# A change to a kernel

A Trainium2 kernel in raw Bass for eight cores. Each change is traced through the code before it is run; then its result is given, and at the end why.

## The inputs

From the reference program:

~~~python
kernel_name = 'mk_metaformer_d1_conv_nhwc512_r4_8652d1'
~~~

The reference program's inputs, by name, type and shape, before any split over the cores:

~~~text
x: float32 [32, 56, 56, 128]
L0_conv_w1: float32 [1, 1, 128, 64]
L0_conv_g1: float32 [64]
L0_conv_b1: float32 [64]
L0_conv_m1: float32 [64]
L0_conv_v1: float32 [64]
L0_conv_w2: float32 [3, 3, 2, 64]
L0_conv_g2: float32 [64]
L0_conv_b2: float32 [64]
L0_conv_m2: float32 [64]
L0_conv_v2: float32 [64]
L0_conv_w3: float32 [1, 1, 64, 128]
L0_conv_g3: float32 [128]
L0_conv_b3: float32 [128]
L0_conv_m3: float32 [128]
L0_conv_v3: float32 [128]
L0_ffn_Wa: float32 [3, 40, 40]
L0_ffn_ba: float32 [3, 40]
L0_ffn_Ws: float32 [3, 40, 40]
L0_ffn_bs: float32 [3, 40]
~~~

## The kernel

This version passes the check below. Parts that the changes do not touch are left out, as marked.

~~~python
from contextlib import ExitStack
import numpy as np
import concourse.bass as bass
from concourse import mybir
F32 = mybir.dt.float32
BF16 = mybir.dt.bfloat16
ALU = mybir.AluOpType
ACT = mybir.ActivationFunctionType
AX_X = mybir.AxisListType.X
P = 128
CORES = 8
BATCH_ALL, HEIGHT, WIDTH, C = 32, 56, 56, 128
BATCH = BATCH_ALL // CORES
CM = 64
HALF = CM // 2
PAIRS = BATCH // 2
NJ, NQ = 7, 8
NPAIR = (NJ + 1) // 2
NK, NO = 4, 2
RING = HEIGHT // (NK * NO)
GROUPS = PAIRS * RING
NT = NJ * P
NH = NT // NO
WPAD = 2
WROW = NJ * NQ * 2
WSLOT = WPAD + WROW
WLEN = RING * NK * WSLOT + 2 * WPAD
WIN_ROWS = (1, 2, 0, 3)
GE = 40
UNITS = 3
U0 = GE + 1
U1 = GE + 2
FW = 32
FB = UNITS * FW
NB = 3
NOUT = 6
H1_COL = (0, 3 * P, 2 * P)
YROWS = 32
YSTEP = 11
NIBBLE = 16
BN_EPS = 0.001
LN1_EPS, LN2_EPS = 1e-6, 1e-5
ROUND = float(2 ** 23)
BIG = float(2 ** 100)
F_NIB, F_HI, F_MID, F_LO, F_ONE, F_OFF = 0, 9, 15, 19, 21, 24
BEHIND = 5
ACT_TILES, ACT_FIRST, FIRST = 3, 2, 5
LAST_FREE = 3
FIRST_TILES = 4
WARM = 8
KEEP_WARM = 5
STEPS = GROUPS + 12
FILLED, FEATURED, DRAINS, LAST_ROWS, LAST_CONV = 6, 9, 14, 17, 19
N_VAR = 1
N_LN = N_VAR + 4
N_RS = 3
N_FEAT = 17
F_READ = 5
N_PICK = 2
N_POST = 8
K_ID, K_W16, K_IOTA, K_EPS, K_NHALF, K_PART = 0, 128, 176, 192, 206, 207
K_END = K_PART + 3
E_BN = K_END
E_W1 = E_BN + 4 * 4
EARLY = E_W1 + CM
L_V2 = 0
L_W3 = L_V2 + 2 * 3 * 2 * HALF
L_L0 = L_W3 + C
L_L1 = L_L0 + 2 * 2 * U0
L_L2 = L_L1 + 2 * UNITS * U1
LATE = L_L2 + (2 * NB - 1) * YROWS
def build(nc, x, early, late, out):
    ctx = ExitStack()
    with ctx:
        def sb(name, shape, dt=F32):
            return ctx.enter_context(nc.sbuf_tensor(name, shape, dt))
        def sem(name):
            return ctx.enter_context(nc.semaphore(name))
        early_sb = sb("early_sb", [P, EARLY])
        late_sb = sb("late_sb", [P, LATE])
        kc = early_sb[:, 0:K_END]
        bn_sb = early_sb[:, E_BN:E_W1].rearrange("p (n s) -> p n s", s=4)
        w1_sb = early_sb[:, E_W1:EARLY]
        v2_sb = late_sb[:, L_V2:L_W3].rearrange("p (h d m) -> p h d m", h=2, d=3)
        w3_raw = late_sb[:, L_W3:L_L0]
        l0_raw = late_sb[0:FB, L_L0:L_L1]
        l1_sb = late_sb[0:UNITS * U0, L_L1:L_L2].rearrange("p (s n) -> p s n", s=2)
        l2_sb = late_sb[0:UNITS * U1, L_L2:LATE].rearrange("p (b n) -> p b n", n=YROWS)
# ... lines 89 to 99 left out
        ident = kc[:, K_ID:K_ID + P]
        first_hit = kc[:, K_W16:K_W16 + 3 * NIBBLE]
        iota1 = kc[:, K_IOTA:K_IOTA + NIBBLE]
        eps = kc[:, K_EPS:K_EPS + 2 * NJ]
        neg_half = kc[:, K_NHALF:K_NHALF + 1]
# ... lines 105 to 123 left out
        flags = sb("flags", [P, NJ, 64], BF16)
        hits = sb("hits", [P, NJ, 3 * NIBBLE], BF16)
        first_bf = sb("first_bf", [P, 3 * NIBBLE], BF16)
        best = sb("best", [P, NJ, 3])
        some = sb("some", [P, NJ, 3])
# ... lines 129 to 133 left out
        yt_sb = sb("yt_sb", [NB * YROWS, P])
        both = sb("both", [P, 2, NJ, 3, 2])
        ysel = sb("ysel", [P, 2, NJ, 3])
        yclip = sb("yclip", [P, 2, NJ, 3])
        active = sb("active", [P, 2, NJ])
        yround = sb("yround", [P, 2, NJ, 2])
        target = sb("target", [P, 2, NJ, 2])
        hot = sb("hot", [P, 2, NJ, 2, NIBBLE])
        pt = ctx.enter_context(nc.psum_tensor("pt", [P, 1024], F32))
        p3 = ctx.enter_context(nc.psum_tensor("p3", [P, 1024], F32))
        p1 = ctx.enter_context(nc.psum_tensor("p1", [P, 512], F32))
        p2 = ctx.enter_context(nc.psum_tensor("p2", [P, 512], F32))
        ph0 = ctx.enter_context(nc.psum_tensor("ph0", [P, 512], F32))
        pm = ctx.enter_context(nc.psum_tensor("pm", [P, 512], F32))
        pyt = p1[0:NB * YROWS, 0:P]
        py = pt[:, NT:NT + NB * YROWS]
# ... lines 150 to 185 left out
        z_act_ready = sem("z_act_ready")
        pick_steps = sem("pick_steps")
        post_steps = [sem(f"post_steps{n}") for n in range(2)]
        BN3_DIAG = 3
        CONV3_SETUP = BN3_DIAG + 1 + 2 * NO
        N_SETUP = CONV3_SETUP + 9 + UNITS + 2
        N_BN = 5
        N_CLEARED = 7
        BN_SCALE1, BN_SCALE2, BN_SCALE3 = 0, 2, 3
        def at(g, count, stage, *part):
            if 0 <= g < count:
                stage(g, *part)
        def act_tiles(g):
            return ACT_FIRST if 1 <= g < FIRST else ACT_TILES
        def feature_rows(g):
            return (p2 if g >= GROUPS - LAST_FREE else ph0)[0:FB, 0:NB * P // 2].bitcast(BF16)
        def layer0_bank(g, c):
            if c == 2 and g == GROUPS - 1:
                return p3[:, 0:512]
            return p3[:, 512:1024] if c == 1 and g >= GROUPS - LAST_FREE else ph0
        def layer1_rows(g, c):
            if g == GROUPS - 1:
                bank, first, n = ((p2, 2 * P, 2 * P), (pm, 2 * P, 2 * P), (ph0, 0, P))[c]
            else:
                bank, first, n = ((p1, 0, 2 * P), (pm, 2 * P, 2 * P), (pm, P, P))[c]
            return bank[0:UNITS * U1, first:first + n]
        with nc.Block() as block:
            @block.sync
            def _(sp):
                def load(g):
                    pair, v = divmod(g, RING)
                    if g >= RING:
                        sp.wait_ge(x1_steps, 2 * (g - RING + 1))
                    if g == 0:
                        sp.dma_start(x_sb[:, v, 0:FIRST_TILES].rearrange("p j c -> p (j c)"), x[g, :, 0:C * FIRST_TILES]).then_inc(x_begun, 16)
                        sp.dma_start(x_sb[:, v, FIRST_TILES:NJ].rearrange("p j c -> p (j c)"), x[g, :, C * FIRST_TILES:NT]).then_inc(x_loaded[v], 16)
                        return
                    if g == 1:
                        sp.wait_ge(x_begun, 16)
                    elif g < 5:
                        sp.wait_ge(x_loaded[g - 2], 16)
                    if g == 4:
                        sp.dma_start(late_sb[:], late).then_inc(late_loaded, 16)
                    sp.dma_start(x_sb[:, v].rearrange("p j c -> p (j c)"), x[g]).then_inc(x_loaded[v], 16)
                def copy_rows(g):
                    pair, v = divmod(g, RING)
                    sp.wait_ge(win_ready, 2 * g + 2)
                    k = NK * v
                    n = NK - 1 if v == RING - 1 else NK
                    sp.dma_start(win[CM:CM + HALF, :, WSLOT * (k + 1):WSLOT * (k + 1 + n)],
                                 win[HALF:CM, :, WSLOT * k:WSLOT * (k + n)]).then_inc(rows_copied[v], 16)
                    n = 1 if v == 0 else 0
                    sp.dma_start(win[CM + HALF:P, :, WSLOT * (k - 1 + n):WSLOT * (k + NK - 1)],
                                 win[0:HALF, :, WSLOT * (k + n):WSLOT * (k + NK)]).then_inc(rows_copied[v], 16)
                def store(g):
                    pair, v = divmod(g, RING)
                    sp.wait_ge(post_steps[g % 2], N_POST * (g // 2 + 1))
                    sp.dma_start(out[g], o_sb[:, v].rearrange("p j c -> p (j c)")).then_inc(out_stored[v], 16)
                for step in range(STEPS):
                    if step < FILLED:
                        at(step, GROUPS, load)
                        at(step - 4, GROUPS, copy_rows)
                    elif step < DRAINS:
                        at(step - 4, GROUPS, copy_rows)
                        at(step, GROUPS, load)
                        at(step - 11, GROUPS, store)
                    else:
                        at(step - 4, GROUPS, copy_rows)
                        at(step - 11, GROUPS, store)
                for v in range(RING):
                    sp.wait_ge(out_stored[v], 16 * PAIRS)
            @block.tensor
            def _(pe):
                def warm_up(_):
                    for n in range(WARM):
                        nc.tensor.matmul(pm[:].rearrange("p (n c) -> p n c", c=P), ones[:], ones[:, None, :].to_broadcast([P, 4, P]),
                                         start=True, stop=True)
                def keep_warm(_):
                    nc.tensor.matmul(pm[:, 0:2 * P].rearrange("p (n c) -> p n c", c=P), ones[:], ones[:, None, :].to_broadcast([P, 2, P]),
                                     start=True, stop=True)
                pe.wait_ge(rings_cleared, 1)
                warm_up(0)
                pe.wait_ge(early_loaded, 16)
                def spread_conv3(_):
                    pe.wait_ge(setup_steps, BN3_DIAG)
                    nc.tensor.matmul(p3[:, 0:2 * C], ones[:], diag[:], start=True, stop=True).then_inc(bn3_psum, 1)
                def transpose(g):
                    v = g % RING
                    pe.wait_ge(z_ready, g + 1)
                    pe.wait_ge(z_act_ready, g + 1)
                    if g >= 1:
                        pe.wait_ge(zt_ready, g)
                    shown = g - 8
                    if shown >= 0:
                        pe.wait_ge(pick_steps, N_PICK * shown + 1)
                    for j in range(NJ):
                        last = nc.tensor.transpose(pt[:, P * j:P * j + P], z_sb[:, v, j], ident)
                    last.then_inc(zt_psum, 1)
                def conv1(g):
# ... lines 285 to 288 left out
                    if g >= 6:
                        pe.wait_ge(h1_ready, 2 * (g - 6) + 1)
                    shown = min(g - 7, GROUPS - 1)
                    if shown >= 0:
                        pe.wait_ge(yt_ready, shown + 1)
# ... lines 294 to 322 left out
                def conv3(g):
                    v = g % RING
                    pe.wait_ge(h2_ready, 2 * (g + 1))
                    if g == 0:
                        pe.wait_ge(setup_steps, CONV3_SETUP)
                    if g >= 1:
                        pe.wait_ge(x1_steps, 2 * g - 1)
                    for j in range(NJ):
                        for o in range(NO):
                            last = nc.tensor.matmul(p3[CM * o:CM * o + CM, P * j:P * j + P], h2_sb[:, j, o], w3_sb[:, o],
                                                    start=True, stop=True)
                    last.then_inc(c3_psum, 1)
# ... lines 335 to 347 left out
                def cols(c):
                    return (0, 2 * P) if c < 2 else (2 * P, P)
# ... lines 350 to 365 left out
                def layer1(g, c):
                    if c == 0 and 1 <= g < GROUPS - 1:
                        pe.wait_ge(yt_ready, g)
                    if c == (2 if g == GROUPS - 1 else 1) and g >= 1:
                        pe.wait_ge(h1_ready, 2 * g)
                    pe.wait_ge(h0_ready, 3 * g + c + 1)
                    lo, n = cols(c)
                    for p in range(2):
                        last = nc.tensor.matmul(layer1_rows(g, c), l1_sb[:, p], h0_sb[:, c, n * p:n * p + n],
                                                start=(p == 0), stop=(p == 1))
                    last.then_inc(h1_psum, 1)
# ... lines 377 to 402 left out
                def outputs(g):
                    v = g % RING
                    pe.wait_ge(yt_ready, g + 1)
                    if g >= 1:
                        pe.wait_ge(pick_steps, N_PICK * (g - 1) + 1)
                    t = min(g + 7, GROUPS - 1)
                    if t >= 0:
                        pe.wait_ge(zt_ready, t + 1)
                    nc.tensor.transpose(py, yt_sb[:], ident[0:NB * YROWS, 0:NB * YROWS]).then_inc(y_psum, 1)
                for step in range(STEPS):
# ... lines 413 to 455 left out
                    elif step == LAST_CONV:
# ... lines 457 to 465 left out
                        at(step - 8, GROUPS, layer1, 1)
                    elif step == LAST_CONV + 1:
                        at(step - 8, GROUPS, layer0, 0)
                        at(step - 8, GROUPS, layer0, 1)
# ... lines 470 to 474 left out
                        at(step - 8, GROUPS, layer1, 1)
                    elif step == LAST_CONV + 2:
                        at(step - 8, GROUPS, features)
                        at(step - 9, GROUPS, layer1, 2)
# ... lines 479 to 485 left out
                        at(step - 8, GROUPS, layer1, 1)
                    elif step == LAST_CONV + 3:
                        layer2_last(0)
                        layer2_last(1)
                        at(step - 9, GROUPS, outputs)
            @block.scalar
            def _(act):
# ... lines 493 to 495 left out
                def zt_out(g):
                    v = g % RING
                    act.wait_ge(zt_psum, g + 1)
                    if g >= RING:
                        act.wait_ge(c1_psum, g - RING + 1)
                    nc.scalar.copy(zt_sb[:, v].rearrange("p j t -> p (j t)"), pt[:, 0:NT]).then_inc(zt_ready, 1)
# ... lines 502 to 515 left out
                def h2_out(g):
                    v = g % RING
                    act.wait_ge(c2_psum, g + 1)
                    if g >= 1:
                        act.wait_ge(c3_psum, g)
                    for o in range(NO):
                        rows = slice(CM * o, CM * o + CM)
                        nc.scalar.activation(h2_sb[rows, :, o].rearrange("p j (a k) -> p j a k", k=NK),
                                             p2[rows, 0:NH].rearrange("p (k j a) -> p j a k", k=NK, j=NJ), ACT.Relu,
                                             scale=bn_scale[rows, BN_SCALE2:BN_SCALE2 + 1],
                                             bias=bn_bias[rows, BN_SCALE2:BN_SCALE2 + 1]).then_inc(h2_ready, 1)
                def normalise_act(g, part):
                    v = g % RING
                    if part == 0:
                        act.wait_ge(rs_steps, N_RS * (g + 1))
                        if g >= RING:
                            act.wait_ge(x1_steps, 2 * (g - RING + 1))
                    for j in range(act_tiles(g) - 1) if part == 0 else range(act_tiles(g) - 1, act_tiles(g)):
                        last = nc.scalar.activation(z_sb[:, v, j], x_sb[:, v, j], ACT.Identity,
                                                    scale=rs_sb[:, v, 0, j:j + 1], bias=rs_sb[:, v, 1, j:j + 1])
                    if part == 1:
                        last.then_inc(z_act_ready, 1)
                def ft_out(g):
                    v = g % RING
                    act.wait_ge(ft_psum, g + 1)
                    if g >= 2:
                        act.wait_ge(h0_psum, 3 * (g - 1))
                    nc.scalar.copy(ft_sb[:, g % 2], feature_rows(g)).then_inc(ft_ready, 1)
                def h0_out(g, c):
                    v = g % RING
                    n = 4 * P if c < 2 else 2 * P
                    act.wait_ge(h0_psum, 3 * g + c + 1)
                    if g >= 1:
                        act.wait_ge(h1_psum, 3 * (g - 1) + c + 1)
                    nc.scalar.activation(h0_sb[:, c, 0:n], layer0_bank(g, c)[0:UNITS * U0, 0:n], ACT.Relu).then_inc(h0_ready, 1)
                def h1_out(g, part):
                    if g == GROUPS - 1:
                        bank, first, lo, n = ((p2, 2 * P, 0, 2 * P), (ph0, 0, 2 * P, P), (pm, 2 * P, 3 * P, 2 * P))[part]
                        act.wait_ge(h1_psum, 3 * g + part + 1)
                    else:
                        bank, first, lo, n = ((p1, 0, 0, 2 * P), (pm, P, 2 * P, 3 * P))[part]
                        act.wait_ge(h1_psum, 3 * g + (1, 3)[part])
                    if g >= 1:
                        act.wait_ge(yt_psum, g)
                    nc.scalar.activation(h1_sb[:, lo:lo + n], bank[0:UNITS * U1, first:first + n], ACT.Relu).then_inc(h1_ready, 1)
                def yt_out(g):
                    v = g % RING
                    act.wait_ge(yt_psum, g + 1)
                    if g >= 1:
                        act.wait_ge(y_psum, g)
                    nc.scalar.copy(yt_sb[:], pyt).then_inc(yt_ready, 1)
                def roots(n):
                    w = n % RING
                    act.wait_ge(ln_steps, N_LN * n + N_VAR)
                    nc.scalar.activation(std[:], veps[:, w], ACT.Sqrt).then_inc(std_ready, 1)
                for step in range(STEPS):
# ... lines 572 to 582 left out
                    elif step < LAST_ROWS:
# ... lines 584 to 598 left out
                        if step < LAST_ROWS - 1:
                            at(step - 8, GROUPS, h1_out, 1)
                    elif step < LAST_CONV:
                        at(step - 8, GROUPS, ft_out)
                        at(step - 5, GROUPS, h2_out)
# ... lines 604 to 609 left out
                        at(step - 8, GROUPS, h0_out, 2)
                    elif step == LAST_CONV:
                        at(step - 8, GROUPS, ft_out)
                        at(step - 9, GROUPS, h1_out, 1)
# ... lines 614 to 618 left out
                        at(step - 7, GROUPS, ft_out)
                    elif step == LAST_CONV + 1:
                        at(step - 2, GROUPS + BEHIND, roots)
                        at(step - 8, GROUPS, h0_out, 0)
# ... lines 623 to 626 left out
                        at(step - 8, GROUPS, h0_out, 2)
                    elif step == LAST_CONV + 2:
                        at(step - 8, GROUPS, ft_out)
                        at(step - 9, GROUPS, h1_out, 1)
# ... lines 631 to 636 left out
                        at(step - 8, GROUPS, h1_out, 2)
                    elif step == LAST_CONV + 3:
                        at(step - 9, GROUPS, yt_out)
            @block.gpsimd
            def _(pool):
                nc.gpsimd.memset(ones[:], 1.0).then_inc(rings_cleared, 1)
                pads = win[:, :, WSLOT:-WSLOT - 2 * WPAD].rearrange("p h (k a) -> p h k a", a=WSLOT)[:, :, :, 0:WPAD]
                nc.gpsimd.memset(pads, 0.0).then_inc(rings_cleared, 1)
                nc.gpsimd.memset(win[:, :, 0:WSLOT], 0.0).then_inc(rings_cleared, 1)
                nc.gpsimd.memset(win[:, :, -WSLOT - 2 * WPAD:], 0.0).then_inc(rings_cleared, 1)
                nc.gpsimd.memset(feat[:], 0.0).then_inc(rings_cleared, 1)
                nc.gpsimd.memset(h2_sb[:], 0.0).then_inc(rings_cleared, 1)
                nc.gpsimd.memset(l0_sb[:], 0.0).then_inc(rings_cleared, 1)
                pool.wait_ge(early_loaded, 16)
                gain, shift, mean, var = (bn_sb[:, n] for n in range(4))
                nc.gpsimd.tensor_scalar(bn_tmp[:], var, 1.0, BN_EPS, ALU.mult, ALU.add).then_inc(bn_folded, 1)
                pool.wait_ge(bn_folded, 1)
                nc.gpsimd.tensor_tensor(bn_bias[:], bn_tmp[:], neg_half.to_broadcast([P, 4]), ALU.pow).then_inc(bn_folded, 1)
                pool.wait_ge(bn_folded, 2)
                nc.gpsimd.tensor_tensor(bn_scale[:], bn_bias[:], gain, ALU.mult).then_inc(bn_folded, 1)
                pool.wait_ge(bn_folded, 3)
                nc.gpsimd.tensor_tensor(bn_tmp[:], bn_scale[:], mean, ALU.mult).then_inc(bn_folded, 1)
                pool.wait_ge(bn_folded, 4)
                nc.gpsimd.tensor_tensor(bn_bias[:], shift, bn_tmp[:], ALU.subtract).then_inc(bn_folded, 1)
                def scales(n):
                    w = n % RING
                    pool.wait_ge(ln_steps, N_LN * (n + 1))
                    nc.gpsimd.tensor_scalar(rs_sb[:, w, 3].rearrange("p (n j) -> p n j", n=2), stats[:, w, :, 0:NJ, 1], -1.0, 1.0,
                                            ALU.mult, ALU.mult).then_inc(rs_steps, 1)
                    nc.gpsimd.tensor_scalar(rs_sb[:, w, 2], rs_sb[:, w, 0], 1.0, 1.0, ALU.mult, ALU.add).then_inc(rs_steps, 1)
                    pool.wait_ge(rs_steps, N_RS * n + 1)
                    nc.gpsimd.tensor_tensor(rs_sb[:, w, 1], rs_sb[:, w, 0], rs_sb[:, w, 3], ALU.mult).then_inc(rs_steps, 1)
                def base_pool(g, part):
                    v = g % RING
                    w = (v + BEHIND) % RING
                    if part == 0:
                        pool.wait_ge(rs_steps, N_RS * (g + BEHIND + 1))
                        pool.wait_ge(feat_steps, N_FEAT * g + F_READ)
                    half = NJ // 2
                    for j in range(half) if part == 0 else range(half, NJ):
                        last = nc.gpsimd.tensor_scalar(o_sb[:, v, j], o_sb[:, v, j], rs_sb[:, w, 2, NJ + j:NJ + j + 1],
                                                       rs_sb[:, w, 1, NJ + j:NJ + j + 1], ALU.mult, ALU.add)
                    if part == 1:
                        last.then_inc(base_ready, 1)
                def normalise(g):
                    v = g % RING
                    pool.wait_ge(rs_steps, N_RS * (g + 1))
                    if g >= RING:
                        pool.wait_ge(x1_steps, 2 * (g - RING + 1))
                    pool.nop(nofuse=True)
                    for j in range(act_tiles(g), NJ):
                        last = nc.gpsimd.tensor_scalar(z_sb[:, v, j], x_sb[:, v, j], rs_sb[:, v, 0, j:j + 1],
                                                       rs_sb[:, v, 1, j:j + 1], ALU.mult, ALU.add)
                    last.then_inc(z_ready, 1)
                for step in range(STEPS):
                    if step < FILLED:
                        at(step, GROUPS + BEHIND, scales)
                        at(step, GROUPS, normalise)
                    elif step < DRAINS:
                        at(step - 8, GROUPS, base_pool, 1)
                        at(step, GROUPS + BEHIND, scales)
                        at(step, GROUPS, normalise)
                        at(step - 7, GROUPS, base_pool, 0)
                    elif step == DRAINS:
                        at(step - 8, GROUPS, base_pool, 1)
                        at(step, GROUPS + BEHIND, scales)
                        at(step - 7, GROUPS, base_pool, 0)
                        at(step - 7, GROUPS, base_pool, 1)
                    else:
                        at(step, GROUPS + BEHIND, scales)
                        if step < DRAINS + 3:
                            for part in range(2):
                                base_pool(2 * step - 22, part)
                            for part in range(2):
                                base_pool(2 * step - 21, part)
                        else:
                            at(step - 5, GROUPS, base_pool, 0)
                            at(step - 5, GROUPS, base_pool, 1)
            @block.vector
            def _(dve):
                nc.vector.memset(warm[:], 1.0).then_inc(warm_ready, 1)
                nc.vector.memset(stats[:], 0.0).then_inc(setup_steps, 1)
                dve.wait_ge(setup_steps, 1)
                def fold_conv3(_):
                    dve.wait_ge(bn_folded, N_BN)
                    nc.vector.tensor_scalar(diag[:, 0:C], ident, bn_scale[:, BN_SCALE3:BN_SCALE3 + 1], None, ALU.mult).then_inc(setup_steps, 1)
                    nc.vector.tensor_scalar(diag[:, C:2 * C], ident, bn_bias[:, BN_SCALE3:BN_SCALE3 + 1], None, ALU.mult).then_inc(setup_steps, 1)
                def split_conv3(_):
                    k = BN3_DIAG
                    dve.wait_ge(late_loaded, 16)
                    dve.wait_ge(rings_cleared, N_CLEARED)
                    dve.wait_ge(bn3_psum, 1)
                    nc.vector.tensor_tensor(w3_sb[:], w3_raw[:, None, :].to_broadcast([P, NO, C]),
                                            p3[:, None, 0:C].to_broadcast([P, NO, C]), ALU.mult).then_inc(setup_steps, 1)
                    dve.wait_ge(setup_steps, k + 1)
                    for o in range(NO):
                        row = CM * (1 - o)
                        nc.vector.tensor_copy(w3_sb[row:row + 1, o], p3[row:row + 1, C:2 * C]).then_inc(setup_steps, 1)
                        nc.vector.memset(h2_sb[row:row + 1, :, o], 1.0).then_inc(setup_steps, 1)
                def split_layer0(_):
                    k = CONV3_SETUP
                    nc.vector.tensor_copy(ident_bf[:], ident).then_inc(setup_steps, 1)
                    nc.vector.tensor_copy(first_bf[:], first_hit).then_inc(setup_steps, 1)
                    dve.wait_ge(rings_cleared, N_CLEARED)
                    ones_cols = feat[:].rearrange("p v (t f) -> p v t f", f=FW)[:, :, 0:NJ, F_ONE:F_ONE + 3]
# ... lines 742 to 747 left out
                    dve.wait_ge(setup_steps, k + 4)
                    nc.vector.tensor_tensor(wide[:], src, part[:, 0], ALU.subtract).then_inc(setup_steps, 1)
                    dve.wait_ge(setup_steps, k + 5)
                    nc.vector.tensor_copy(part[:, 1], wide[:]).then_inc(setup_steps, 1)
                    dve.wait_ge(setup_steps, k + 6)
                    nc.vector.tensor_tensor(part[:, 2], wide[:], part[:, 1], ALU.subtract).then_inc(setup_steps, 1)
                    dve.wait_ge(setup_steps, k + 7)
                    nc.vector.tensor_scalar(wide[:], part[:, 0], pick[0], None, ALU.mult).then_inc(setup_steps, 1)
                    dve.wait_ge(setup_steps, k + 8)
                    nc.vector.scalar_tensor_tensor(wide[:], part[:, 1], pick[1], wide[:], ALU.mult, ALU.add).then_inc(setup_steps, 1)
                    dve.wait_ge(setup_steps, k + 9)
                    to = [(FW * t, l0_sb[FW * t:FW * t + FW, 0:2, :, U0 * t:U0 * t + U0].rearrange("p a s n -> p (a s) n"), 0, 4) for t in range(UNITS)]
                    to += [(0, l0_sb[0:FW, 2, :, U0 * a:U0 * a + U0], 2 * a, 2) for a in range(2)]
                    for row, dst, first, n in to:
                        rows, cols = slice(row, row + FW), slice(U0 * first, U0 * (first + n))
                        nc.vector.scalar_tensor_tensor(dst, part[rows, 2, cols].rearrange("p (s n) -> p s n", n=U0), pick[2][rows],
                                                       wide[rows, cols].rearrange("p (s n) -> p s n", n=U0),
                                                       ALU.mult, ALU.add).then_inc(setup_steps, 1)
                def pair_of(tiles, i):
                    if 2 * i + 1 < NJ:
                        return tiles[:, 2 * i:2 * i + 2].rearrange("p t c -> p c t")
                    return tiles[:, 2 * i, :, None].to_broadcast([P, C, 2])
                def stats1(g, i):
                    pair, v = divmod(g, RING)
                    if g == 0 and i == 0:
                        dve.wait_ge(x_begun, 16)
                    if i == (FIRST_TILES // 2 if g == 0 else 0):
                        dve.wait_ge(x_loaded[v], 16 * (pair + 1))
                    last = nc.vector.bn_stats(stats[:, v, 0, 2 * i:2 * i + 2].rearrange("p t s -> p (t s)"), pair_of(x_sb[:, v], i))
                    if i == NPAIR - 1:
                        last.then_inc(stats1_taken, 1)
                def stats2(g, i):
                    v = g % RING
                    if i == 0:
                        dve.wait_ge(x1_steps, 2 * (g + 1))
                    last = nc.vector.bn_stats(stats[:, (v + BEHIND) % RING, 1, 2 * i:2 * i + 2].rearrange("p t s -> p (t s)"),
                                              pair_of(o_sb[:, v], i))
                    if i == NPAIR - 1:
                        last.then_inc(stats2_taken, 1)
                def moments(n):
                    w = n % RING
                    if n == 0:
                        dve.wait_ge(early_loaded, 16)
                    dve.wait_ge(stats1_taken, min(n, GROUPS - 1) + 1)
                    if n >= BEHIND:
                        dve.wait_ge(stats2_taken, n - BEHIND + 1)
                    if n >= RING:
                        dve.wait_ge(z_ready, n - RING + 1)
                        dve.wait_ge(z_act_ready, n - RING + 1)
                    nc.vector.scalar_tensor_tensor(veps[:, w].rearrange("p (n j) -> p n j", n=2), stats[:, w, :, 0:NJ, 2], 1.0 / C,
                                                   eps.rearrange("p (n j) -> p n j", n=2), ALU.mult, ALU.add).then_inc(ln_steps, 1)
                def inverse(n, part):
                    w = n % RING
# ... lines 801 to 810 left out
                    else:
                        dve.wait_ge(ln_steps, k + 3)
                        old = n - RING - BEHIND
                        if old >= 0:
                            dve.wait_ge(base_ready, old + 1)
                        nc.vector.scalar_tensor_tensor(rs_sb[:, w, 0], near_one[:], 1.5, inv[:], ALU.add, ALU.mult).then_inc(ln_steps, 1)
                def residual(g, part):
                    pair, v = divmod(g, RING)
                    z = z_sb[:, v].rearrange("p j c -> p (j c)")
                    if part == 0:
                        dve.wait_ge(c3_psum, g + 1)
                        nc.vector.tensor_tensor(z, p3[:, 0:NT], z, ALU.add).then_inc(x1_steps, 1)
                    else:
                        dve.wait_ge(x1_steps, 2 * g + 1)
                        if g >= RING:
                            dve.wait_ge(out_stored[v], 16 * pair)
                        nc.vector.scalar_tensor_tensor(o_sb[:, v].rearrange("p j c -> p (j c)"), z, 0.0, x_sb[:, v].rearrange("p j c -> p (j c)"),
                                                       ALU.max, ALU.add).then_inc(x1_steps, 1)
                def features(g, part):
                    v = g % RING
# ... lines 831 to 834 left out
                    def spread(ap, n):
                        return ap[:, :, :, None].to_broadcast([P, NJ, ap.shape[2], n])
                    def each(ap, n):
                        return ap[:, :, None].to_broadcast([P, NJ, n])
                    if part == 0:
                        dve.wait_ge(ln_steps, N_LN * (g + BEHIND + 1))
                        nc.vector.tensor_tensor(tvar[:], veps[:, w, NJ:], rs_sb[:, w, 0, NJ:], ALU.mult).then_inc(feat_steps, 1)
                        nc.vector.scalar_tensor_tensor(cen[:], each(stats[:, w, 1, 0:NJ, 1], 2), -1.0, o_sb[:, v, :, 45:47], ALU.mult, ALU.add).then_inc(feat_steps, 1)
                    elif part == 1:
                        dve.wait_ge(feat_steps, k + 1)
                        nc.vector.scalar_tensor_tensor(thr[:], tvar[:], 0.5, stats[:, w, 1, 0:NJ, 1], ALU.mult, ALU.add).then_inc(feat_steps, 1)
                        dve.wait_ge(feat_steps, k + 2)
                        nc.vector.tensor_tensor(yv[:], cen[:], each(rs_sb[:, w, 0, NJ:], 2), ALU.mult).then_inc(feat_steps, 1)
# ... lines 848 to 855 left out
                    elif part == 3:
                        if g == 0:
                            dve.wait_ge(setup_steps, N_SETUP)
                        dve.wait_ge(feat_steps, k + 5)
                        nc.vector.tensor_tensor(hits[:], flags[:, :, NIBBLE:64], first_bf[:, None, :].to_broadcast([P, NJ, 3 * NIBBLE]),
                                                ALU.mult).then_inc(feat_steps, 1)
                        dve.wait_ge(feat_steps, k + 6)
                        nc.vector.tensor_tensor(rest[:], yv[:], f[:, :, F_HI:F_MID:3], ALU.subtract).then_inc(feat_steps, 1)
                        if g >= RING:
                            dve.wait_ge(pick_steps, N_PICK * (g - RING + 1))
                        nc.vector.tensor_tensor(m[:, :, 0], flags[:, :, 0], flags[:, :, 1], ALU.mult).then_inc(feat_steps, 1)
                    elif part == 4:
                        dve.wait_ge(feat_steps, k + 7)
                        nc.vector.tensor_reduce(best[:], hits[:].rearrange("p t (a n) -> p t a n", n=NIBBLE), AX_X, ALU.min).then_inc(feat_steps, 1)
                        dve.wait_ge(feat_steps, k + 8)
                        nc.vector.tensor_copy(f[:, :, F_MID:F_LO].rearrange("p t (a n) -> p t a n", n=2), spread(rest[:], 2)).then_inc(feat_steps, 1)
                        dve.wait_ge(feat_steps, k + 9)
                        nc.vector.tensor_tensor(notadd[:], flags[:, :, 0], m[:, :, 0], ALU.subtract).then_inc(feat_steps, 1)
                    elif part == 5:
                        dve.wait_ge(feat_steps, k + 10)
                        nc.vector.tensor_scalar(some[:], best[:], 0.0, None, ALU.is_lt).then_inc(feat_steps, 1)
                        dve.wait_ge(feat_steps, k + 11)
                        nc.vector.tensor_tensor(f[:, :, F_LO:F_ONE], rest[:], f[:, :, F_MID:F_LO:2], ALU.subtract).then_inc(feat_steps, 1)
                        dve.wait_ge(feat_steps, k + 12)
                        nc.vector.tensor_tensor(m[:, :, 1], notadd[:], flags[:, :, 2], ALU.mult).then_inc(feat_steps, 1)
                    else:
                        dve.wait_ge(feat_steps, k + 13)
                        nc.vector.scalar_tensor_tensor(f[:, :, F_NIB:F_HI].rearrange("p t (a n) -> p t a n", n=3), spread(best[:], 3), float(NIBBLE),
                                                       spread(some[:], 3), ALU.add, ALU.mult).then_inc(feat_steps, 1)
                        dve.wait_ge(feat_steps, k + 15)
                        nc.vector.tensor_scalar(f[:, :, F_OFF:F_OFF + 2], m, -1.0, 1.0, ALU.mult, ALU.add).then_inc(feat_steps, 1)
                def post(g, part):
                    v = g % RING
                    k = N_POST * (g // 2)
                    done = post_steps[g % 2]
                    m = picks[:, v]
                    chosen, on = both[:, g % 2], active[:, g % 2]
                    if part == 0:
                        dve.wait_ge(y_psum, g + 1)
                        nc.vector.tensor_tensor(chosen, py[:, 0:NJ * YSTEP].rearrange("p (t n) -> p t n", n=YSTEP)[:, :, 0:NOUT].rearrange("p t (a s) -> p t a s", s=2),
                                                      m[:, :, None, :].to_broadcast([P, NJ, 3, 2]), ALU.mult).then_inc(pick_steps, 1)
                        nc.vector.tensor_tensor(on, m[:, :, 0], m[:, :, 1], ALU.add).then_inc(pick_steps, 1)
                    elif part == 1:
                        dve.wait_ge(pick_steps, N_PICK * (g + 1))
                        nc.vector.tensor_tensor(ysel[:, g % 2], chosen[:, :, :, 0], chosen[:, :, :, 1], ALU.add).then_inc(done, 1)
                    elif part == 2:
                        dve.wait_ge(done, k + 1)
                        nc.vector.tensor_scalar(yclip[:, g % 2], ysel[:, g % 2], 0.0, float(NIBBLE - 1), ALU.max, ALU.min).then_inc(done, 1)
                    elif part == 3:
                        dve.wait_ge(done, k + 2)
                        nc.vector.tensor_scalar(yround[:, g % 2], yclip[:, g % 2, :, 0:2], ROUND, ROUND, ALU.add, ALU.subtract).then_inc(done, 1)
                    elif part == 4:
                        dve.wait_ge(done, k + 3)
                        nc.vector.scalar_tensor_tensor(target[:, g % 2], yround[:, g % 2], 1.0, on[:, :, None].to_broadcast([P, NJ, 2]),
                                                             ALU.add, ALU.mult).then_inc(done, 1)
                    elif part == 5:
                        dve.wait_ge(done, k + 4)
                        nc.vector.tensor_tensor(hot[:, g % 2], iota1[:, None, None, :].to_broadcast([P, NJ, 2, NIBBLE]),
                                                      target[:, g % 2, :, :, None].to_broadcast([P, NJ, 2, NIBBLE]), ALU.is_equal).then_inc(done, 1)
                    elif part in (6, 7):
                        n, lo = ((0, 32), (1, 36))[part - 6]
                        dve.wait_ge(done, k + part - 1)
                        if part == 6:
                            dve.wait_ge(base_ready, g + 1)
                        o = o_sb[:, v, :, lo:lo + NIBBLE]
                        nc.vector.scalar_tensor_tensor(o, hot[:, g % 2, :, n], 2.0, o, ALU.mult, ALU.add).then_inc(done, 1)
                    else:
                        dve.wait_ge(done, k + 7)
                        o = o_sb[:, v, :, 40]
                        nc.vector.scalar_tensor_tensor(o, yclip[:, g % 2, :, 2], 0.5, o, ALU.is_gt, ALU.add).then_inc(done, 1)
                for step in range(STEPS):
                    if step < FILLED:
# ... lines 928 to 937 left out
                    elif step < FEATURED:
# ... lines 939 to 975 left out
                        at(step - 8, GROUPS, features, 2)
                    elif step < LAST_CONV + 1:
                        at(step - 9, GROUPS, features, 3)
                        at(step - 3, GROUPS + BEHIND, inverse, 0)
# ... lines 980 to 1005 left out
                        at(step - 8, GROUPS, features, 0)
                        at(step - 8, GROUPS, features, 1)
                        at(step - 8, GROUPS, features, 2)
                    elif step == LAST_CONV + 1:
                        at(step - 9, GROUPS, features, 3)
                        at(step - 3, GROUPS + BEHIND, inverse, 0)
                        at(step - 9, GROUPS, features, 4)
                        at(step - 3, GROUPS + BEHIND, inverse, 1)
                        at(step - 9, GROUPS, features, 5)
                        at(step - 3, GROUPS + BEHIND, inverse, 2)
                        at(step - 9, GROUPS, features, 6)
                        at(step - 3, GROUPS + BEHIND, inverse, 3)
                        at(step - 7, GROUPS, residual, 0)
                        at(step - 11, GROUPS, post, 0)
                        at(step - 8, GROUPS, features, 0)
                        at(step - 8, GROUPS, features, 1)
                        at(step - 8, GROUPS, features, 2)
                        at(step - 8, GROUPS, features, 3)
                        at(step - 8, GROUPS, features, 4)
                        at(step - 8, GROUPS, features, 5)
                        at(step - 8, GROUPS, features, 6)
                        at(step - 7, GROUPS, residual, 1)
                        at(step - 7, GROUPS, stats2, 0)
                        at(step - 7, GROUPS, stats2, 1)
                        at(step - 7, GROUPS, stats2, 2)
                        at(step - 7, GROUPS, stats2, 3)
                        at(step - 2, GROUPS + BEHIND, moments)
                        at(step - 12, GROUPS, post, 5)
                        at(step - 12, GROUPS, post, 6)
                        at(step - 12, GROUPS, post, 7)
                    elif step == LAST_CONV + 2:
                        at(step - 3, GROUPS + BEHIND, inverse, 0)
                        at(step - 13, GROUPS, post, 8)
                        at(step - 3, GROUPS + BEHIND, inverse, 1)
                        at(step - 12, GROUPS, post, 1)
                        at(step - 3, GROUPS + BEHIND, inverse, 2)
                        at(step - 12, GROUPS, post, 2)
                        at(step - 3, GROUPS + BEHIND, inverse, 3)
                        at(step - 11, GROUPS, post, 0)
                        at(step - 8, GROUPS, features, 0)
                        at(step - 8, GROUPS, features, 1)
                        at(step - 8, GROUPS, features, 2)
                        at(step - 8, GROUPS, features, 3)
                        at(step - 8, GROUPS, features, 4)
                        at(step - 8, GROUPS, features, 5)
                        at(step - 8, GROUPS, features, 6)
                        at(step - 12, GROUPS, post, 3)
                        at(step - 11, GROUPS, post, 1)
                        at(step - 12, GROUPS, post, 4)
                        at(step - 11, GROUPS, post, 2)
                        at(step - 12, GROUPS, post, 5)
                        at(step - 11, GROUPS, post, 3)
                        at(step - 12, GROUPS, post, 6)
                        at(step - 11, GROUPS, post, 4)
                        at(step - 12, GROUPS, post, 7)
                        at(step - 11, GROUPS, post, 5)
                        at(step - 12, GROUPS, post, 8)
                        at(step - 11, GROUPS, post, 6)
                    elif step == LAST_CONV + 3:
                        at(step - 12, GROUPS, post, 7)
                        at(step - 11, GROUPS, post, 0)
                        at(step - 12, GROUPS, post, 8)
                        at(step - 11, GROUPS, post, 1)
                        at(step - 11, GROUPS, post, 2)
                        at(step - 11, GROUPS, post, 3)
                        at(step - 11, GROUPS, post, 4)
                        at(step - 11, GROUPS, post, 5)
                        at(step - 11, GROUPS, post, 6)
                        at(step - 11, GROUPS, post, 7)
                        at(step - 11, GROUPS, post, 8)
                    else:
                        at(step - 11, GROUPS, post, 0)
                        at(step - 11, GROUPS, post, 1)
                        at(step - 11, GROUPS, post, 2)
                        at(step - 11, GROUPS, post, 3)
                        at(step - 11, GROUPS, post, 4)
                        at(step - 11, GROUPS, post, 5)
                        at(step - 11, GROUPS, post, 6)
                        at(step - 11, GROUPS, post, 7)
                        at(step - 11, GROUPS, post, 8)
def _constants():
    k = np.zeros((P, K_END), np.float32)
    k[:, K_ID:K_ID + P] = np.eye(P)
    k[:, K_W16:K_W16 + 48] = np.tile(np.arange(-16, 0), 3)
    k[:, K_IOTA:K_IOTA + 16] = np.arange(1, 17)
    k[:, K_EPS:K_EPS + NJ] = LN1_EPS
    k[:, K_EPS + NJ:K_EPS + 2 * NJ] = LN2_EPS
    k[:, K_NHALF] = -0.5
    for row, part in _feature_parts():
        for t in range(UNITS):
            k[FW * t + row, K_PART + part] = 1.0
    return k
def _feature_parts():
    rows = [(F_NIB + 3 * a + n, n) for a in range(3) for n in range(3)]
    rows += [(F_HI + 3 * a + n, n) for a in range(2) for n in range(3)]
    rows += [(F_MID + 2 * a + n, n) for a in range(2) for n in range(2)]
    rows += [(F_LO + a, 0) for a in range(2)]
    rows += [(F_ONE + n, n) for n in range(3)]
    rows += [(F_OFF + a, 0) for a in range(2)]
    return rows
def _layer0(W, b):
    out = np.zeros((2, 2, FW, U0), np.float32)
    for pos in range(2):
        for p in range(2):
# ... lines 1110 to 1121 left out
            o[F_OFF + p, GE] = -1.0
    return out
def _place(inputs):
    f = {n.replace("L0_conv_", "").replace("L0_ffn_", ""): np.asarray(a) for n, a in inputs.items()}
    W, bias = (f["Wa"], f["Ws"]), (f["ba"], f["bs"])
    bn = np.zeros((P, 4, 4), np.float32)
    for n, part in enumerate("gbmv"):
        p1, p2, p3 = f[part + "1"], f[part + "2"], f[part + "3"]
        bn[:, n, 0] = np.tile(p1[:HALF], 4)
        bn[:, n, 1] = np.tile(p1[HALF:], 4)
        bn[:, n, 2] = np.tile(p2, 2)
# ... lines 1133 to 1141 left out
    l0 = np.tile(_layer0(W, bias).transpose(2, 0, 1, 3), (UNITS, 1, 1, 1))
# ... lines 1143 to 1149 left out
        def head(t, m, row, which):
            l2[t, :GE, m, row] = W[p][2][which]
            l2[t, GE + p, m, row] = bias[p][2][which]
# ... lines 1153 to 1166 left out
    for first, part in ((0, _constants()), (E_BN, bn), (E_W1, f["w1"].reshape(C, CM))):
        early[:, first:first + part.size // P] = part.reshape(P, -1)
    w3 = np.tile(f["w3"].reshape(CM, C), (NO, 1))
    for first, rows, part in ((L_V2, P, v2), (L_W3, P, w3), (L_L0, FB, l0), (L_L1, UNITS * U0, l1), (L_L2, UNITS * U1, l2)):
        late[:rows, first:first + part.size // rows] = part.reshape(rows, -1)
    return {"early": early, "late": late}
IMAGE_DIMS = (PAIRS, 2, RING, NK, NO, NJ, NQ, C)
GROUP_ORDER = (0, 2, 4, 6, 1, 3, 5, 7)
def _to_groups(images):
    return np.ascontiguousarray(images.reshape(IMAGE_DIMS).transpose(GROUP_ORDER)).reshape(GROUPS, P, NT)
def _from_groups(groups):
    dims = [IMAGE_DIMS[d] for d in GROUP_ORDER]
    return groups.reshape(dims).transpose(np.argsort(GROUP_ORDER)).reshape(BATCH, HEIGHT, WIDTH, C)
def kernel(**inputs):
    import concourse.bacc as bacc
    from concourse.bass_utils import run_bass_kernel_spmd as run
    nc = bacc.Bacc("TRN2", target_bir_lowering=False, num_devices=CORES)
    weights = {f"{n}_dram": a for n, a in _place({n: a for n, a in inputs.items() if n != "x"}).items()}
    x = np.asarray(inputs["x"]).reshape(CORES, BATCH, HEIGHT, WIDTH, C)
    per_core = [{"x_dram": _to_groups(x[core]), **weights} for core in range(CORES)]
    args = [nc.dram_tensor(n, a.shape, mybir.dt.from_np(a.dtype), kind="ExternalInput").ap() for n, a in per_core[0].items()]
    args.append(nc.dram_tensor("out_dram", (GROUPS, P, NT), F32, kind="ExternalOutput").ap())
    build(nc, *args)
    results = run(nc, per_core, core_ids=list(range(CORES))).results
    return np.concatenate([_from_groups(r["out_dram"]) for r in results], axis=0)
~~~

## The check

Each version is built for the chip and then run in the instruction-level simulator with its race detector on. The run must end, and the outputs must be finite and agree with the reference within bounds. A version can fail by a data race, a semaphore race, a deadlock, NaN or inf, wrong values, a read of memory that it has not written, or a refusal by the build. The simulator fills memory that was never written with NaN and refuses most reads of bytes that still belong to an earlier tile. The race detector takes semaphore waits and drains, with what follows from them, as order. Queue order serves between TensorE's matmuls and transposes, except in the row-tile case below; on another engine it does not order a compute instruction's write after an earlier compute instruction's read, whatever the distance. It also counts as data races, when nothing orders them, two engines on one PSUM bank and 32-partition quadrant, reads included; two matmuls from different row tiles of one tiling mode into one bank and quadrant; and two Pool instructions in which different Q7 cores both read or both write the same 16 partitions, the cores being counted from each operand's start partition. A wait on an engine's compute instruction covers its earlier compute instructions. Most reads of SBUF or PSUM bytes last written under another tensor's name are refused, padding included.

## Change 1, to the kernel above

~~~diff
--- before.py
+++ after.py
@@ -58,6 +58,7 @@
 F_READ = 5
 N_PICK = 2
 N_POST = 8
+POOL_POSTS = (6, 7, 8, 9)
 K_ID, K_W16, K_IOTA, K_EPS, K_NHALF, K_PART = 0, 128, 176, 192, 206, 207
 K_END = K_PART + 3
 E_BN = K_END
@@ -688,6 +689,19 @@
                         last = nc.gpsimd.tensor_scalar(z_sb[:, v, j], x_sb[:, v, j], rs_sb[:, v, 0, j:j + 1],
                                                        rs_sb[:, v, 1, j:j + 1], ALU.mult, ALU.add)
                     last.then_inc(z_ready, 1)
+                def post(g):
+                    v = g % RING
+                    k = N_POST * (g // 2)
+                    done = post_steps[g % 2]
+                    chosen, on = both[:, g % 2], active[:, g % 2]
+                    pool.wait_ge(pick_steps, N_PICK * (g + 1))
+                    nc.gpsimd.tensor_tensor(ysel[:, g % 2], chosen[:, :, :, 0], chosen[:, :, :, 1], ALU.add).then_inc(done, 1)
+                    pool.wait_ge(done, k + 1)
+                    nc.gpsimd.tensor_scalar(yclip[:, g % 2], ysel[:, g % 2], 0.0, float(NIBBLE - 1), ALU.max, ALU.min).then_inc(done, 1)
+                    pool.wait_ge(done, k + 2)
+                    nc.gpsimd.tensor_scalar(yround[:, g % 2], yclip[:, g % 2, :, 0:2], ROUND, ROUND - 1.0, ALU.add, ALU.subtract).then_inc(done, 1)
+                    pool.wait_ge(done, k + 3)
+                    nc.gpsimd.tensor_tensor(target[:, g % 2], yround[:, g % 2], on[:, :, None].to_broadcast([P, NJ, 2]), ALU.mult).then_inc(done, 1)
                 for step in range(STEPS):
                     if step < FILLED:
                         at(step, GROUPS + BEHIND, scales)
@@ -702,16 +716,27 @@
                         at(step, GROUPS + BEHIND, scales)
                         at(step - 7, GROUPS, base_pool, 0)
                         at(step - 7, GROUPS, base_pool, 1)
+                        post(6)
+                    elif step == DRAINS + 1:
+                        at(step, GROUPS + BEHIND, scales)
+                        for part in range(2):
+                            base_pool(8, part)
+                        post(7)
+                        for part in range(2):
+                            base_pool(9, part)
+                    elif step == DRAINS + 2:
+                        at(step, GROUPS + BEHIND, scales)
+                        for part in range(2):
+                            base_pool(10, part)
+                        post(8)
+                        for part in range(2):
+                            base_pool(11, part)
                     else:
                         at(step, GROUPS + BEHIND, scales)
-                        if step < DRAINS + 3:
-                            for part in range(2):
-                                base_pool(2 * step - 22, part)
-                            for part in range(2):
-                                base_pool(2 * step - 21, part)
-                        else:
-                            at(step - 5, GROUPS, base_pool, 0)
-                            at(step - 5, GROUPS, base_pool, 1)
+                        if step == DRAINS + 3:
+                            post(9)
+                        at(step - 5, GROUPS, base_pool, 0)
+                        at(step - 5, GROUPS, base_pool, 1)
             @block.vector
             def _(dve):
                 nc.vector.memset(warm[:], 1.0).then_inc(warm_ready, 1)
@@ -890,8 +915,12 @@
                     done = post_steps[g % 2]
                     m = picks[:, v]
                     chosen, on = both[:, g % 2], active[:, g % 2]
+                    if g in POOL_POSTS and 0 < part < 5:
+                        return
                     if part == 0:
                         dve.wait_ge(y_psum, g + 1)
+                        if g - 2 in POOL_POSTS:
+                            dve.wait_ge(done, k)
                         nc.vector.tensor_tensor(chosen, py[:, 0:NJ * YSTEP].rearrange("p (t n) -> p t n", n=YSTEP)[:, :, 0:NOUT].rearrange("p t (a s) -> p t a s", s=2),
                                                       m[:, :, None, :].to_broadcast([P, NJ, 3, 2]), ALU.mult).then_inc(pick_steps, 1)
                         nc.vector.tensor_tensor(on, m[:, :, 0], m[:, :, 1], ALU.add).then_inc(pick_steps, 1)
@@ -1033,15 +1062,13 @@
                         at(step - 12, GROUPS, post, 5)
                         at(step - 12, GROUPS, post, 6)
                         at(step - 12, GROUPS, post, 7)
+                        at(step - 12, GROUPS, post, 8)
                     elif step == LAST_CONV + 2:
                         at(step - 3, GROUPS + BEHIND, inverse, 0)
-                        at(step - 13, GROUPS, post, 8)
                         at(step - 3, GROUPS + BEHIND, inverse, 1)
-                        at(step - 12, GROUPS, post, 1)
+                        at(step - 11, GROUPS, post, 0)
                         at(step - 3, GROUPS + BEHIND, inverse, 2)
-                        at(step - 12, GROUPS, post, 2)
                         at(step - 3, GROUPS + BEHIND, inverse, 3)
-                        at(step - 11, GROUPS, post, 0)
                         at(step - 8, GROUPS, features, 0)
                         at(step - 8, GROUPS, features, 1)
                         at(step - 8, GROUPS, features, 2)
@@ -1049,26 +1076,14 @@
                         at(step - 8, GROUPS, features, 4)
                         at(step - 8, GROUPS, features, 5)
                         at(step - 8, GROUPS, features, 6)
-                        at(step - 12, GROUPS, post, 3)
                         at(step - 11, GROUPS, post, 1)
-                        at(step - 12, GROUPS, post, 4)
+                        at(step - 12, GROUPS, post, 5)
                         at(step - 11, GROUPS, post, 2)
-                        at(step - 12, GROUPS, post, 5)
+                        at(step - 12, GROUPS, post, 6)
                         at(step - 11, GROUPS, post, 3)
-                        at(step - 12, GROUPS, post, 6)
+                        at(step - 12, GROUPS, post, 7)
                         at(step - 11, GROUPS, post, 4)
-                        at(step - 12, GROUPS, post, 7)
-                        at(step - 11, GROUPS, post, 5)
                         at(step - 12, GROUPS, post, 8)
-                        at(step - 11, GROUPS, post, 6)
-                    elif step == LAST_CONV + 3:
-                        at(step - 12, GROUPS, post, 7)
-                        at(step - 11, GROUPS, post, 0)
-                        at(step - 12, GROUPS, post, 8)
-                        at(step - 11, GROUPS, post, 1)
-                        at(step - 11, GROUPS, post, 2)
-                        at(step - 11, GROUPS, post, 3)
-                        at(step - 11, GROUPS, post, 4)
                         at(step - 11, GROUPS, post, 5)
                         at(step - 11, GROUPS, post, 6)
                         at(step - 11, GROUPS, post, 7)
~~~

### Trace

1. The diff, in order.
 - `POOL_POSTS = (6, 7, 8, 9)` is added.
 - The Pool block gains `post(g)`, four instructions over `both`, `ysel`, `yclip`, `yround`, `active`, `target`, with waits on `pick_steps` and `post_steps[g % 2]`.
 - The Pool loop places `post(6)` at step 14, `post(7)` at 15 between `base_pool(8)` and `base_pool(9)`, `post(8)` at 16 between 10 and 11, and `post(9)` at 17 before `base_pool(12)`.
 - DVE `post` returns for parts 1 to 4 of those groups, and part 0 gains `dve.wait_ge(done, k)` when `g - 2 in POOL_POSTS`.
 - The DVE lists change: step 20 gains `post` 8 of step - 12; step 21 is reordered and absorbs the rest of group 10; the `LAST_CONV + 3` branch is removed, so step 22 takes the `else` list.

2. Sizes: BATCH is 4, PAIRS 2, RING 7, GROUPS 14, STEPS 26. The last base group is 13, the last `scales` is 18.

3. Does the Pool loop still cover every base group once? Step 14 does 7; step 15 does 8, 9; step 16 does 10, 11; step 17 does `step - 5` = 12; step 18 does 13; step 19 gives 14, refused by `at`. `scales` runs at every step to 18. Coverage is complete.

4. Does each DVE post part still run once for groups 8 to 13? Step 20 has post(9,0) and post(8,5..8). Step 21 has post(10,0), post(10,1..4), post(9,5..8), then post(10,5..8), the last through the unchanged part 8 line. Steps 22, 23, 24 run parts 0 to 8 of 11, 12, 13. Post(9,1..4), formerly in step 21, would return anyway. Calls for earlier groups lie in left-out DVE lines; parts 1 to 4 there return for 6 to 8.

5. Semaphore counts: Pool raises `done` by 4, DVE parts 5 to 8 by 4, total `N_POST` = 8. For g = 6, k = 24: Pool reaches 28, DVE part 5 waits 28, part 8 leaves 32. `store(6)` waits 32. For g = 9, k = 32: 36, then 40. Counts agree.

6. Could different increments meet a wait on `done`, now that two engines raise it? For g = 6 Pool first waits `pick_steps` 14, raised by DVE post(6,0). That covers earlier DVE instructions, post(4,8) included if it was issued before. Its exact line is left out; the printed step 20 lacks a step - 13 call, so post(7,8) is issued by step 19, and the old step 21 put post(8,8) ahead of post(10,0). For g = 8, post(8,0) itself waits `done` 32, so all of group 6 precedes it. DVE raises nothing on that semaphore between Pool's 25 and 28, because part 5 waits 28. No competing increment appears.

7. Pool's own chain: `ysel` write, wait k+1, `yclip`, wait k+2, `yround`, wait k+3, `target`. The Trainium skill's GPSIMD page says consecutive Pool instructions are no barrier between Q7 cores; each dependent pair here has a completion wait. All operands start at partition 0 with 128 partitions, so the cores keep their own rows.

8. Write-after-read against DVE. Pool post(8) overwrites `ysel[0]`, `yclip[0]`, `yround[0]`, `target[0]`; the last DVE reader is post(6,8) of `yclip`. Post(8,0) waited for 32, and Pool waited `pick_steps` 18. In the other direction, post(8,0) overwrites `both[0]` and `active[0]`, which Pool read in post(6): 32 follows Pool's 28. Post(10,0) waits 40 and post(11,0) waits 40 on the other semaphore, covering Pool 8 and 9. Post(12,0) has no new wait; its readers post(10,1) and post(10,4) are DVE, already awaited by post(10,2) at 41 and post(10,5) at 44. Post(12,2) waits 49, which includes post(10,8)'s 48. Closed.

9. Does `dve.wait_ge(done, k)` block DVE on something later in its own queue? Post(10,0) at step 21 needs 40, given by post(8,8), now the last line of step 20. Post(11,0) at step 22 needs post(9,8), in step 21. Post(9,0) at step 20 needs post(7,8), no longer due after step 19. Post(8,0) at step 19 needs post(6,8); that call is unprinted, but a branch serving step 19 with part 8 at step - 12 would issue it at step 18. No cycle on the printed lines.

10. Does Pool block on DVE while DVE needs later Pool work?
 - Post(6) needs post(6,0) of DVE step 17; `scales(14)` just before already needs inverse(14,3) of step 17. Post(6,6) needs `base_ready` 7, from base_pool(6).
 - Post(7) needs DVE step 18; ahead of it base_pool(8) needs `feat_steps` 141, step 16. Post(7,5) follows post(7,0).
 - Post(8) needs post(8,0), step 19; base_pool(11) behind it needs `feat_steps` 192, also step 19.
 - Post(9) needs post(9,0), step 20; `scales(17)` ahead needs inverse(17,3), step 20. Post(9,5) is in step 21. Post(9,6) needs `base_ready` 10, from base_pool(9) in Pool step 15; post(10,6) needs 11, from base_pool(10) in Pool step 16.
 - base_pool(12) needs `feat_steps` 209, step 20, and `scales(17)`; base_pool(13) needs features(13) and `scales(18)`, step 21. `inverse(18,3)` needs only `base_ready` 7.
 Every need points backward.

11. Post(10,0) moved ahead of inverse(18,2) and (18,3). Can `y_psum` 11 depend on those? PE `outputs(10)` needs `yt_ready` 11, `pick_steps` 19 and `zt_ready` 14. ACT's `roots(18)` waits only the moments count. Features(13) came after post(10,0) before too. The exact PE placement is left out, but no printed wait ties `y_psum` to the inverse parts. `outputs(11)` waits 21, after post(10,0) has read `py`, so the bank is not shared.

12. Removed waits: parts 1 to 4 on DVE took with them the `pick_steps` wait and k+1 to k+3; part 5's k+4 follows Pool's chain. Post(9,5) writes `hot[1]`, previously read by post(7,7), whose increment lies below 36.

13. Values: `yround` is now (y + 2^23) - (2^23 - 1). 8388607 is exact in fp32, y lies in 0..15, so the first sum rounds to an integer and the result is round(y) + 1. Multiplying by `on` equals the former (round(y) + 1) * on. The skill says GPSIMD's ordinary elementwise path computes in fp32. DVE reads `target` only in part 5, so the new meaning of `yround` reaches nothing else.

14. Legality: Pool operands are all SBUF fp32, at most three dims: 128x7x3 and 128x7x2, with a step-0 broadcast like `neg_half.to_broadcast`. No PSUM operand reaches Pool. The skill does not list ALU operations per engine; max, min, add and subtract are plain arithmetic. Every byte read is written first under its own name by DVE part 0 or by Pool.

15. Weighing: nothing followed to a failure. The riskiest access is DVE part 0 of g + 2 overwriting `both` and `active` while Pool may still read them; `dve.wait_ge(done, k)` closes it. The remaining risk is hidden call order around steps 17 to 19, which could matter for deadlock. The expectation is that the check passes.

Verdict before the run: it passes the check (chance of passing: 84 in 100).

### Result

The version passed the check.

## Why change 1 passed

A near version deadlocked:

~~~text
DeadlockException: Deadlock detected!
simulate(): machine quiescent with 17 timeline(s) still parked — deadlock:
  core 0 I-1325: parked on SemWait { wait: SyncWait { sync_type: semaphore, id: 155, ant_name: Some("pick_steps"), wait_mode: sem_ge_imm, wait_value: Some(21), wait_reg: None }, receive_overhead_ns: 12 }
  core 0 I-138: parked on SemWait { wait: SyncWait { sync_type: semaphore, id: 156, ant_name: Some("post_steps0"), wait_mode: sem_ge_imm, wait_value: Some(40), wait_reg: None }, receive_overhead_ns: 0 }
[cut]
~~~

From that version to this one:

~~~diff
--- before.py
+++ after.py
@@ -1060,12 +1060,12 @@
                         at(step - 7, GROUPS, stats2, 3)
                         at(step - 2, GROUPS + BEHIND, moments)
+                        at(step - 12, GROUPS, post, 5)
+                        at(step - 12, GROUPS, post, 6)
+                        at(step - 12, GROUPS, post, 7)
+                        at(step - 12, GROUPS, post, 8)
                     elif step == LAST_CONV + 2:
+                        at(step - 3, GROUPS + BEHIND, inverse, 0)
+                        at(step - 3, GROUPS + BEHIND, inverse, 1)
                         at(step - 11, GROUPS, post, 0)
-                        at(step - 11, GROUPS, post, 1)
-                        at(step - 11, GROUPS, post, 2)
-                        at(step - 3, GROUPS + BEHIND, inverse, 0)
-                        at(step - 11, GROUPS, post, 3)
-                        at(step - 3, GROUPS + BEHIND, inverse, 1)
-                        at(step - 11, GROUPS, post, 4)
                         at(step - 3, GROUPS + BEHIND, inverse, 2)
                         at(step - 3, GROUPS + BEHIND, inverse, 3)
@@ -1077,4 +1077,12 @@
                         at(step - 8, GROUPS, features, 5)
                         at(step - 8, GROUPS, features, 6)
+                        at(step - 11, GROUPS, post, 1)
+                        at(step - 12, GROUPS, post, 5)
+                        at(step - 11, GROUPS, post, 2)
+                        at(step - 12, GROUPS, post, 6)
+                        at(step - 11, GROUPS, post, 3)
+                        at(step - 12, GROUPS, post, 7)
+                        at(step - 11, GROUPS, post, 4)
+                        at(step - 12, GROUPS, post, 8)
                         at(step - 11, GROUPS, post, 5)
                         at(step - 11, GROUPS, post, 6)
~~~

The likeliest break was the added `dve.wait_ge(done, k)` in DVE part 0. For group 10, k = 8 × 5 = 40 on `post_steps[0]`. Group 8 starts at 32, Pool's four instructions reach 36, and only DVE `post(8, 5)` to `post(8, 8)` reach 40. They must therefore stand before `post(10, 0)` on the same in-order queue. The passing version issues them at the end of step 20, closed by the added `at(step - 12, GROUPS, post, 8)`.

In the near version the four `step - 12` lines are gone from step 20 and appear nowhere else, so the count stays at 36. I-138 is parked on `post_steps0` at 40. That wait is in both `post(10, 0)` and `store(8)`, and the message does not say which it is. I-1325 wants `pick_steps` 21, which fits the wait in `outputs(11)` (2 × 10 + 1). Only the first instruction of `post(10, 0)` raises it to 21, so DVE never got through that part.

The second hunk restores the same parts for group 9, without which `post(11, 0)` would wait for 40 on `post_steps[1]` (not run alone). In the near version these increments are absent, not merely late. That one issued after the wait would fail as well follows from the in-order queue: an increment that a wait needs from its own queue must be issued ahead of it.

On a chip. No chip run of this version is shown, and a pass in the simulator leaves that open.

The trace in hindsight. The forecast was right. Step 9 decided it: "needs 40, given by post(8,8), now the last line of step 20". Steps 5 and 8 supply the counts 36, 40, 44 and 49, and they recount correctly. One phrase in step 10 holds for Pool's counts alone: "`inverse(18,3)` needs only `base_ready` 7". The code also has `dve.wait_ge(ln_steps, k + 3)`, a count DVE itself raises, so the no-cycle finding stands. Steps 6 and 9 could only infer or assume the placing of `post(4, 8)`, `post(6, 8)` and `post(7, 8)`, whose calls are in left-out lines, and step 11 left the PE placing open. The pass settles, in the simulator, that those orders neither deadlock nor race.

To carry over. When an added wait at the head of a stage asks for the full count of an earlier group, and that group's parts are split over two engines, list every call that raises the count and check that those on the waiting engine's own queue are issued before the wait.
